# A change to a kernel

A Trainium2 kernel in raw Bass. Each change is traced through the code before it is run; then its result is given, and at the end why.

## The inputs

From the reference program:

~~~python
kernel_name = 'mk_xattn_ffn_d2_seqx_r8_640e4c'
~~~

The reference program's inputs, by name, type and shape:

~~~text
x: float32 [2, 256, 512]
ctx_4096: float32 [2, 512, 512]
mask_1x1xSxS2_ff0: float32 [1, 1, 256, 512]
L0_xattn_x1_scale: float32 [1]
L0_xattn_x1_zp: float32 [1]
L0_xattn_x2_scale: float32 [1]
L0_xattn_x2_zp: float32 [1]
L0_ffn_w_gate: float32 [1376, 512]
L0_ffn_w_up: float32 [1376, 512]
L0_ffn_w_down: float32 [512, 1376]
L1_xattn_q_proj_w: float32 [4096, 512]
L1_xattn_k_proj_w: float32 [1024, 512]
L1_xattn_v_proj_w: float32 [1024, 512]
L1_xattn_o_proj_w: float32 [512, 4096]
L1_xattn_q_norm_w: float32 [128]
L1_xattn_k_norm_w: float32 [128]
L1_ffn_router_w: float32 [512, 16]
L1_ffn_router_b: float32 [16]
L1_ffn_router_bias: float32 [16]
L1_ffn_ew1: float32 [16, 512, 128]
L1_ffn_eb1: float32 [16, 128]
L1_ffn_ew2: float32 [16, 512, 128]
L1_ffn_eb2: float32 [16, 128]
L1_ffn_ew3: float32 [16, 128, 512]
L1_ffn_eb3: float32 [16, 512]
L1_ffn_sw1: float32 [512, 256]
L1_ffn_sb1: float32 [256]
L1_ffn_sw2: float32 [512, 256]
L1_ffn_sb2: float32 [256]
L1_ffn_sw3: float32 [256, 512]
L1_ffn_sb3: float32 [512]
~~~

## The kernel

This version passes the check below. Parts that the changes do not touch are left out, as marked.

~~~python
import concourse.bass as bass
from concourse import mybir
from contextlib import ExitStack
F32 = mybir.dt.float32
F16 = mybir.dt.float16
BF16 = mybir.dt.bfloat16
I32 = mybir.dt.int32
U16 = mybir.dt.uint16
ALU = mybir.AluOpType
ACT = mybir.ActivationFunctionType
AX = mybir.AxisListType
P = 128
B, SQ, D = 2, 256, 512
SKV = 512
TOK, KV = B * SQ, B * SKV
NT = TOK // P
KD = D // P
MT = KV // P
F = 1376
FT = (F + P - 1) // P
QB = 32
NCH = 3 * FT
H, HK, DH = 32, 8, 128
R = H // HK
NE, NS, INTER = 16, 2, 128
EX = NE + NS
# ... lines 27 to 30 left out
SX = 16.0
SW = 64.0
SXW = SX * SW
SINT = 2.0 ** -8
SP = 1024.0
RAW = 7
DQ = 3
# ... lines 38 to 46 left out
        self.eng, self.sem, self.n, self.k = eng, sem, 0, 0
# ... lines 48 to 51 left out
    def link(self, ins):
        self.eng.wait_ge(self.sem, self.mark(ins))
# ... lines 54 to 74 left out
def block_kernel(nc, x, ctx, ctx_t, quant_par, ident_in, ffn_w, kv_w, mask, norm_w, wq, wo,
                 router_w, router_b, moe_w, moe_b, moe_b3, tri_in, out):
    es = ExitStack()
    with es:
# ... lines 79 to 94 left out
        xn = carve(8, (NT, D))
        xt = [carve(16, (KD, TOK), F16), carve(20, (KD, TOK), F16)]
        ct = [carve(24, (KD, KV), F16), carve(32, (KD, KV), F16)]
        kt = carve(40, (2 * HK, KV), F16)
        vv = [carve(72, (MT, HK * DH), F16), carve(88, (MT, HK * DH), F16)]
        ctx_t_raw = carve(88, (KD, KV))
        ctx_raw = carve(150, (MT, D))
        xn_int = carve(8, (NT, D), I32)
        q2 = carve(166, (MT, D), BF16)
        q1 = carve(174, (NT, D), BF16)
        q1t = carve(178, (KD, TOK), BF16)
# ... lines 106 to 108 left out
        kw_raw = carve(126, (KD, D))
# ... lines 110 to 119 left out
        vf = [carve(182, (2, D)), carve(12, (2, D))]
# ... lines 121 to 158 left out
        ones = small("ones", [P], BF16)
# ... lines 160 to 167 left out
        rsum = small("rsum", [NT])
# ... lines 169 to 173 left out
        aqp = small("aqp", [5, 8])
# ... lines 175 to 188 left out
        def cols(v, a, n):
            return v[:, bass.ds(a, n)]
        ps = es.enter_context(nc.psum_tensor("ps", [P, 8, 512], F32))
        def bank(i):
            return one(ps, i)
        def hidden_bank(n, k):
            return bank(k + (4 if n == 0 else 0))
        def key_bank(u):
# ... lines 197 to 202 stand in the diff
        def sem(name):
            assert name not in names
            names.add(name)
            return es.enter_context(nc.semaphore(name))
        in_x, in_par, in_ctx, in_ctt = sem("in_x"), sem("in_par"), sem("in_ctx"), sem("in_ctt")
        in_raw, in_kw, in_mask, in_aq, in_ao = [sem("in_raw0"), sem("in_raw1")], sem("in_kw"), sem("in_mask"), sem("in_aq"), sem("in_ao")
        in_me, in_mp, stored = sem("in_me"), sem("in_mp"), sem("stored")
        own_v, own_a, own_g = sem("own_v"), sem("own_a"), sem("own_g")
        const_g, const_v = sem("const_g"), sem("const_v")
        var_ready, rstd_ready = sem("var_ready"), sem("rstd_ready")
        q_consts, q1_ready, q1t_ps, q1t_ready = sem("q_consts"), sem("q1_ready"), sem("q1t_ps"), sem("q1t_ready")
        q2_ready, col_ps, col_added, x1_ps = sem("q2_ready"), sem("col_ps"), sem("col_added"), sem("x1_ps")
        ctx_scaled = sem("ctx_scaled")
# ... lines 216 to 222 stand in the diff
        k_t, k_out = sem("k_t"), sem("k_out")
        v_ps, v_cp, v_lo = sem("v_ps"), sem("v_cp"), sem("v_lo")
        w_inv, w_div, w_mag, w_rnd, w_deq, w_t, w_hi, w_lo = (sem("w_inv"), sem("w_div"), sem("w_mag"), sem("w_rnd"),
                                                              sem("w_deq"), sem("w_t"), sem("w_hi"), sem("w_lo"))
        f_ps, f_cp = sem("f_ps"), sem("f_cp")
# ... lines 228 to 244 left out
            sem("m_hl"), sem("m_y"), sem("m_x"))
        block = es.enter_context(nc.Block())
        @block.sync
        def _(sp):
            sp.dma_start(xres, x).then_inc(in_x, 16)
# ... lines 250 to 256 stand in the diff
                if n >= 2:
                    sp.wait_ge(in_raw[n % 2], 16 * (n // 2))
                if n >= RAW:
                    sp.wait_ge(w_deq, n - RAW + 1)
                sp.dma_start(raws[n % RAW], ffn_w[:, n]).then_inc(in_raw[n % 2], 16)
            def kw_load(c):
                if c >= 1:
# ... lines 264 to 269 stand in the diff
            ring(RAW)
            kw_load(2)
            for n in range(RAW + 1, NCH):
                ring(n)
                if n == FT + 9:
                    kw_load(3)
            sp.wait_ge(k_ps, 2 * MT)
            sp.dma_start(aq_raw[:, 0], wq[0]).then_inc(in_aq, 16)
            sp.dma_start(ao_raw[:, 0], wo[0]).then_inc(in_ao, 16)
            sp.wait_ge(d_ps, NT)
            sp.dma_start(mk, mask).then_inc(in_mask, 16)
            sp.dma_start(mb[:, :, :], moe_b).then_inc(in_mp, 16)
            sp.dma_start(b3[0:NE + 1, 0], moe_b3).then_inc(in_mp, 16)
            sp.dma_start(rw_raw, router_w).then_inc(in_mp, 16)
            sp.dma_start(rbb, router_b).then_inc(in_mp, 16)
            sp.dma_start(tri, tri_in).then_inc(in_mp, 16)
            def load_q(g):
                sp_wait(aw_lo, g * 8 - 4)
                src = wq[g] if isinstance(g, int) else wq[bass.ds(g, 1)].squeeze(0)
                sp.dma_start(aq_raw[:, 0], src).then_inc(in_aq, 16)
            def load_o(g):
                sp_wait(aw_lo, g * 8)
                src = wo[g] if isinstance(g, int) else wo[bass.ds(g, 1)].squeeze(0)
                sp.dma_start(ao_raw[:, 0], src).then_inc(in_ao, 16)
            def load_experts(e):
                if e >= 1:
                    sp.wait_ge(in_me, 16 * e)
                sp.dma_start(me_raw[:, e], moe_w[expert_at(e)]).then_inc(in_me, 16)
# ... lines 298 to 305 left out
            def expert_weights(e):
# ... lines 307 to 309 left out
                src = moe_w[w] if isinstance(w, int) else moe_w[bass.ds(w, 1)].squeeze(0)
                sp.dma_start(one(me_raw, e % ER), src).then_inc(in_me, 16)
            plain_loop(sp, ER, EX - 1, expert_weights)
            expert_weights(EX - 1)
            for t in range(NT):
                sp.wait_ge(m_x, (sums(EX - 1) - 1) * NT + t + 1)
                sp.dma_start(out[:, t], xres[:, t]).then_inc(stored, 16)
            sp.wait_ge(stored, 16 * NT)
        @block.gpsimd
        def _(g):
            own = Chain(g, own_g)
            g.memset(nh[:, :], -0.5).then_inc(const_g, 1)
            g.memset(ones[:, :], 1.0).then_inc(const_g, 1)
            g.wait_ge(const_g, 1)
            def rstd(k, lo=0, hi=NT):
# ... lines 325 to 333 stand in the diff
                g.tensor_scalar(kw_raw[:, k], kw_raw[:, k], SW, 1.0, ALU.mult, ALU.mult).then_inc(kw_sc, 1)
            def kw_low(c, k):
# ... lines 336 to 346 stand in the diff
                s = one(dsi, n % SC).unsqueeze(2).broadcast_to([P, D // QB, QB])
                g.tensor_tensor(v, v, s, ALU.mult).then_inc(w_div, 1)
            def scale_back(n):
                g.wait_ge(w_rnd, n + 1)
                v = raws[n % RAW].rearrange("p (a b) -> p a b", b=QB)
                s = one(dsc, n % SC).unsqueeze(2).broadcast_to([P, D // QB, QB])
                if n >= DQ:
                    g.wait_ge(w_t, n - DQ + 1)
                g.tensor_tensor(deq[:, n % DQ].rearrange("p (a b) -> p a b", b=QB), v, s, ALU.mult).then_inc(w_deq, 1)
            def weights(n):
                if n + 3 < NCH:
                    scale_back(n + 3)
                if n + 5 < NCH:
                    divide(n + 5)
# ... lines 361 to 367 stand in the diff
                if u >= 2:
                    g.wait_ge(k_nm, u - 1)
                g.tensor_tensor(rk[:, u % 2], ss[:, u % 2], nh[:, 0:R], ALU.pow).then_inc(k_rs, 1)
            def k_low(u):
# ... lines 372 to 409 stand in the diff
                    weights(1 + k)
            for j in range(1, 5):
                weights(2 * j + 2)
# ... lines 413 to 419 stand in the diff
                    kw_scale(3, 0)
                    kw_scale(3, 1)
                weights(2 * j + 12)
# ... lines 423 to 429 stand in the diff
            assert 17 + KD == 2 * FT - 1
            weights(2 * FT - 1)
            weights(2 * FT)
            for i in range(1, FT - 1):
# ... lines 434 to 439 left out
            for u in range(4, 2 * MT):
                k_pow(u)
                k_low(u - 1)
            k_low(2 * MT - 1)
            def attention_split(g_, part, half, between=None):
                pieces = []
                for k in (2 * half, 2 * half + 1):
                    src = (aq_raw, ao_raw)[part][:, 0, k * D:(k + 1) * D]
                    lo, hi = (cols(one(w, g_ % 2), k * D, D) for w in ((aq, ao)[part][1], (aq, ao)[part][0]))
                    pieces.append((k, src, lo, hi))
                    if k == 0:
                        wait_apart(g, (in_aq, in_ao)[part], (g_ + 1) * 16, (const_g, 2))
                    g.tensor_scalar(src, src, SW, 1.0, ALU.mult, ALU.mult).then_inc(aw_sc, 1)
                if between:
                    between()
                for k, src, lo, hi in pieces:
                    g.wait_ge(aw_hi, g_ * 8 + part * 4 + k + 1)
                    g.tensor_tensor(lo, src, hi, ALU.subtract).then_inc(aw_lo, 1)
# ... lines 458 to 488 left out
            def low_in(e, q):
                g.wait_ge(m_hi_in, e + 1)
                g.tensor_tensor(me[1][:, q, 0:2 * D], one(me_raw, e % ER)[:, 0:2 * D], me[0][:, q, 0:2 * D],
                                ALU.subtract).then_inc(m_lo_in, 1)
            def low_out(e, q):
                g.wait_ge(m_hi_out, e + 1)
                g.tensor_tensor(me[1][:, q, 2 * D:3 * D], one(me_raw, e % ER)[:, 2 * D:3 * D],
                                me[0][:, q, 2 * D:3 * D], ALU.subtract).then_inc(m_lo_out, 1)
            attention_step(HK - 1, 1, False)
            rstd(2, 0, 1)
            attention_step(HK - 1, 2, False)
            rstd(3, 1, 2)
            attention_step(HK - 1, 3, False)
            low_in(0, 0)
            rstd(4, 2, 3)
            low_out(0, 0)
            low_in(1, 1)
            rstd(5, 3, 4)
# ... lines 507 to 513 left out
        def _(a):
            def copy(out_, in_, scale=1.0, bias=0.0):
                return a.activation(out_, in_, ACT.Copy, scale=scale, bias=bias)
            a.wait_ge(in_ctx, 16)
            a.wait_ge(q_consts, 1)
# ... lines 519 to 539 stand in the diff
                a.activation(xres[:, t], xres[:, t], ACT.Identity, bias=rsum[:, t:t + 1], scale=1.0).then_inc(row_added, 1)
            def hidden_high(n, scale):
                for k in range(KD):
                    a.wait_ge(xt_ps, KD * n + k + 1)
                    copy(xt[0][:, k], hidden_bank(n, k), scale).then_inc(xt_hi, 1)
            def round_weights(n):
                w = raws[n % RAW]
                a.wait_ge(w_div, n + 1)
                copy(w, w, SW, MAGIC).then_inc(w_mag, 1)
                a.wait_ge(w_mag, n + 1)
                copy(w, w, 1.0, -MAGIC).then_inc(w_rnd, 1)
            def v_out(u):
                c, m = u // MT, u % MT
                src = bank(2 + u % 2)
                a.wait_ge(v_ps, u + 1)
# ... lines 555 to 561 stand in the diff
                    a.wait_ge(k_ms, u - 1)
                a.activation(sq0[:, u % 2], key_bank(u), ACT.Square).then_inc(k_sq, 1)
            def k_high(u):
                a.wait_ge(k_rs, u + 1)
                if u >= 1:
# ... lines 567 to 569 left out
                for h in range(R):
                    ins = copy(kn0[:, 0, h * DH:(h + 1) * DH], key_bank(u)[:, h * DH:(h + 1) * DH],
# ... lines 572 to 576 left out
                copy(ks[:, u % 2, :, 0:DH], quarters(kn0[:, 0])).then_inc(k_hi, 1)
            def key_out(u):
                c, m = u // MT, u % MT
                a.wait_ge(k_t, u + 1)
                copy(kt[:, 2 * R * c:2 * R * (c + 1), m * P:(m + 1) * P],
                     key_bank(u).bitcast(F16).rearrange("p (a b) -> p a b", b=P)).then_inc(k_out, 1)
            def weight_high(n):
                a.wait_ge(w_t, n + 1)
# ... lines 585 to 608 stand in the diff
            def tile_turn(n, dst):
                weight_high(n + 2)
                if n + 4 < NCH:
                    round_weights(n + 4)
                tile_out(n, dst)
# ... lines 614 to 626 stand in the diff
                a.wait_ge(g_dq, i + 1)
                a.activation(sig[:, i % 2], gateq[:, i], ACT.Sigmoid, scale=aqp[:, 2, 3:4]).then_inc(own_a, 1)
                a.wait_ge(own_a, i + 1)
                copy(s16[:, i % SB], sig[:, i % 2], 65536.0).then_inc(s_y, 1)
            weight_high(2 * FT + 2)
            round_weights(2 * FT + 4)
            a.activation(warm[:, :], nh[:, 0:1], ACT.Sigmoid)
            a.wait_ge(par_ready, 3)
            a.wait_ge(v_lo, 2 * MT)
            for i in range(FT):
# ... lines 637 to 639 left out
                if 0 < i < FT - 2:
                    weight_high(2 * FT + i + 2)
                if 0 < i < FT - 4:
                    round_weights(2 * FT + i + 4)
# ... lines 644 to 651 left out
            for u in range(4, 2 * MT):
                if u + 2 < 2 * MT:
# ... lines 654 to 656 left out
                if u < 2 * MT - 1:
                    k_high(u)
                key_out(u - 1)
            def attention_high(g_, part, k):
                n = g_ * 8 + part * 4 + k
                a.wait_ge(aw_sc, n + 1)
                copy(cols(one((aq, ao)[part][0], g_ % 2), k * D, D),
                     (aq_raw, ao_raw)[part][:, 0, k * D:(k + 1) * D]).then_inc(aw_hi, 1)
            def out_high(i):
                a.wait_ge(o_int, i + 1)
                copy(one(og[0], i), one(gateq, i), SINT).then_inc(o_hi, 1)
            out_high(0)
            out_high(1)
            k_high(2 * MT - 1)
# ... lines 671 to 673 left out
            key_out(2 * MT - 1)
            def tile_high(t):
                a.wait_ge(h_ps, t + 1)
                copy(xt[0][:, :, t * P:(t + 1) * P], quarters(bank(6 + t % 2)), SX).then_inc(h_hi, 1)
# ... lines 678 to 680 left out
            def q_high(u):
                a.wait_ge(a_qt, u + 1)
                copy(qt[0], quarters(bank(5)), nws[:, 0:1]).then_inc(a_qh, 1)
            def o_high(u):
                a.wait_ge(a_o, u + 1)
                copy(ot[0], quarters(bank(6)), 1.0 / SP).then_inc(a_oh, 1)
            def p_high(u, h):
# ... lines 688 to 690 left out
                copy(pt[0][:, :, h * P:(h + 1) * P], quarters(bank(h))).then_inc(a_ph, 1)
# ... lines 692 to 729 left out
            def scale(e):
                wait_apart(a, in_me, (e + 1) * 16, (in_ctt, 16))
                copy(one(me_raw, e % ER), one(me_raw, e % ER), SW).then_inc(m_sc, 1)
            def high_in(e, q):
                if not isinstance(e, int) or e >= 2:
                    wait_apart(a, m_h, (e - 1) * 2, (in_ctt, 16))
                wait_apart(a, m_sc, e + 1, (in_ctt, 16))
                copy(me[0][:, q, 0:2 * D], one(me_raw, e % ER)[:, 0:2 * D]).then_inc(m_hi_in, 1)
            def high_out(e, q):
                if not isinstance(e, int) or e >= 2:
                    wait_apart(a, m_y, sums(e - 2) * NT, (in_ctt, 16))
                wait_apart(a, m_sc, e + 1, (in_ctt, 16))
                copy(me[0][:, q, 2 * D:3 * D], one(me_raw, e % ER)[:, 2 * D:3 * D]).then_inc(m_hi_out, 1)
# ... lines 743 to 747 left out
            def expert_high(t):
                a.wait_ge(xe_ps, t + 1)
                copy(xt[0][:, :, t * P:(t + 1) * P], quarters(bank(4 + t % 2)), SX).then_inc(xe_hi, 1)
# ... lines 751 to 762 left out
            def gates_out():
                a.wait_ge(g_t, 1)
                copy(gt[0:NE + 1, 0], bank(1)[0:NE + 1, :]).then_inc(g_c, 1)
# ... lines 766 to 771 left out
            def expert_step(j, s, sigmoid_done=False, between=None):
# ... lines 773 to 780 left out
                copy(ht[0][:, q], hv[:, q], 2.0 ** -16).then_inc(m_hh, 1)
# ... lines 782 to 803 left out
        def _(pe):
# ... lines 805 to 810 left out
            for k in range(KD):
                for t in range(NT):
                    mm = pe.transpose(bank(k).bitcast(BF16)[:, t * P:(t + 1) * P], q1[:, t, k * P:(k + 1) * P],
                                      identb[:, :])
                mm.then_inc(q1t_ps, 1)
            pe.wait_ge(const_g, 2)
            for b in range(B):
                pe.wait_ge(q2_ready, b + 1)
                for k in range(KD):
                    mm = pe.matmul(bank(6 + b), ones[:, :], q2[:, b * KD + k], start=k == 0, stop=k == KD - 1)
                mm.then_inc(col_ps, 1)
# ... lines 822 to 828 stand in the diff
                for k in range(KD):
                    mm = pe.matmul(bank((4, 5, 0, 1)[t]), q1t[:, k, t * P:(t + 1) * P], q2[:, t // 2 * KD + k],
                                   start=k == 0, stop=k == KD - 1)
                mm.then_inc(x1_ps, 1)
            def spread(k):
# ... lines 834 to 838 left out
            def hidden_transposes(n):
                for t in range(NT):
                    pe.wait_ge(xn_ready, t + 1)
                    for k in range(KD):
                        mm = pe.transpose(hidden_bank(n, k)[:, t * P:(t + 1) * P], xn[:, t, k * P:(k + 1) * P], ident[:, :])
                        if t == NT - 1:
                            mm.then_inc(xt_ps, 1)
            def weight_transposes(n):
# ... lines 847 to 849 left out
                for k in range(KD):
                    mm = pe.transpose(weight_bank(n)[:, k * P:(k + 1) * P], deq[:, n % DQ, k * P:(k + 1) * P], ident[:, :])
                mm.then_inc(w_t, 1)
            def kv_product(c, m, dst):
                for k in range(KD):
                    lhs = [cols(h[:, k], m * P, P) for h in ct]
                    rhs = [cols(one(h, c), k * D, D) for h in kw]
                    mm = product(dst, lhs, rhs, k == 0, k == KD - 1)
                return mm
# ... lines 859 to 864 stand in the diff
            def k_unit(u):
                c, m = u // MT, u % MT
                pe.wait_ge(kw_lo, KD * (KW // 2 + c + 1))
# ... lines 868 to 885 stand in the diff
                    mm = pe.transpose(key_bank(u).bitcast(F16)[:, i * P:(i + 1) * P],
                                      ks[:, u % 2].rearrange("p a b -> p (a b)")[:, i * P:(i + 1) * P], identh[:, :])
                mm.then_inc(k_t, 1)
            def tile(base, i, odd):
# ... lines 890 to 894 left out
                for k in range(KD):
                    lhs = [cols(one(h, i), k * P, P) for h in wf]
                    mm = product(bank(odd), lhs, [h[:, k] for h in xt], k == 0, k == KD - 1)
                mm.then_inc(f_ps, 1)
            pe.wait_ge(xt_lo, KD)
            for i in range(3):
                tile(0, i, i % 2)
# ... lines 902 to 913 stand in the diff
            pe.wait_ge(f_cp, 2 * FT)
            pe.wait_ge(w_lo, 2 * FT)
            for u in range(4):
                k_unit(u)
# ... lines 918 to 926 left out
            for u in range(6, 2 * MT):
# ... lines 928 to 930 left out
            for u in range(2 * MT - 3, 2 * MT):
                key_transposes(u)
            def down(i, t, first=False, last=False):
                lhs = [cols(one(h, i), t * P, P) for h in og]
# ... lines 935 to 939 left out
            def down_tile(t):
                for i in range(FT - LATE, FT):
                    pe.wait_ge(o_lo, i + 1)
                    mm = down(i, t, last=i == FT - 1)
                mm.then_inc(d_ps, 1)
            def tile_transposes(t):
# ... lines 946 to 948 left out
                for k in range(KD):
                    mm = pe.transpose(bank(6 + t % 2)[:, k * P:(k + 1) * P], xn[:, t, k * P:(k + 1) * P], ident[:, :])
                mm.then_inc(h_ps, 1)
            pe.wait_ge(w_lo, NCH)
            pe.wait_ge(k_out, 2 * MT - 3)
            down_chunk(0, first=True)
            plain_loop(pe, 1, FT - LATE, down_chunk)
            pe.wait_ge(k_out, 2 * MT)
# ... lines 957 to 961 left out
            def q_unit(j, s):
# ... lines 963 to 970 left out
                for k in range(KD):
                    rhs = [cols(one(h, par_), k * D, D) for h in aq]
                    mm = product(bank(4), [h[:, k, t * P:(t + 1) * P] for h in xt], rhs, k == 0, k == KD - 1)
                mm.then_inc(a_q, 1)
            def q_transposes(u):
# ... lines 976 to 978 left out
                for h in range(R):
                    mm = pe.transpose(bank(5)[:, h * P:(h + 1) * P], qn[:, 0, h * P:(h + 1) * P], ident[:, :])
                mm.then_inc(a_qt, 1)
            def scores(j, s):
                u, grp, b = 4 * j + s, j + s // 4, s % 4 // 2
                pe.wait_ge(a_ql, u + 1)
                for h in range(R):
# ... lines 986 to 989 left out
                    rhs = [cols(one(kt, 2 * (grp) + i), b * SKV, SKV) for i in range(2)]
                    product(bank(h), [w[:, h] for w in qt], rhs, True, True).then_inc(a_s, 1)
            def values(j, s):
# ... lines 993 to 998 left out
                for k in range(KD):
                    lhs = [cols(w[:, b * KD + k], grp * DH, DH) for w in vv]
                    mm = product(bank(6), lhs, [w[:, k] for w in pt], k == 0, k == KD - 1)
                mm.then_inc(a_o, 1)
            def p_transposes(u):
                for h in range(R):
                    pe.wait_ge(a_p, 4 * u + h + 1)
                    for k in range(KD):
                        mm = pe.transpose(bank(h)[:, k * P:(k + 1) * P], sc[:, h, k * P:(k + 1) * P], ident[:, :])
                    mm.then_inc(a_pt, 1)
            def project(j, s):
# ... lines 1010 to 1015 left out
                for h in range(R):
                    rhs = [cols(one(w, par_), h * D, D) for w in ao]
                    mm = product(bank(7), [w[:, h] for w in ot], rhs, h == 0, h == R - 1)
                mm.then_inc(a_y, 1)
# ... lines 1020 to 1044 left out
            def expert_transposes(t):
# ... lines 1046 to 1048 left out
                for k in range(KD):
                    mm = pe.transpose(bank(4 + t % 2)[:, k * P:(k + 1) * P], xn[:, t, k * P:(k + 1) * P], ident[:, :])
                mm.then_inc(xe_ps, 1)
            def hidden(e, q, pieces=((0, TOK),)):
# ... lines 1053 to 1055 left out
                for lo, hi in pieces:
                    for i in range(2):
                        if (not isinstance(e, int) or e >= 4) and i == 1:
                            pe.wait_ge(g_c, 1)
                        for k in range(KD):
                            lhs = [w[:, q, i * D + k * P:i * D + (k + 1) * P] for w in me]
                            mm = product(bank(2 * q + i)[:, lo:hi], lhs, [h[:, k, lo:hi] for h in xt], k == 0, k == KD - 1)
                        if hi == TOK:
                            mm.then_inc(m_h, 1)
# ... lines 1065 to 1083 left out
            def router():
                pe.wait_ge(r_ws, 2)
                for t in range(NT):
                    for k in range(KD):
                        for i in range(2):
                            for w in range(2):
                                mm = pe.matmul(bank(7)[:, t * NE:(t + 1) * NE], xt[i][:, k, t * P:(t + 1) * P], rw[w][:, k],
                                               start=k + i + w == 0, stop=k == KD - 1 and i + w == 2)
                mm.then_inc(r_ps, 1)
# ... lines 1093 to 1114 left out
            for t in range(NT):
                mm = pe.transpose(bank(1)[0:NE + 1, t * P:(t + 1) * P], gts[:, t, 1:EX], ident[:, :])
            mm.then_inc(g_t, 1)
# ... lines 1118 to 1128 left out
        def _(v):
# ... lines 1130 to 1132 left out
            def ts(out_, x_, s1, o1, s2=None, o2=ALU.bypass):
                return v.tensor_scalar(out_, x_, s1, s2, o1, o2)
# ... lines 1135 to 1144 left out
            ts(nws[:, 0:1], nws[:, 0:1], SW / DH ** 0.5, ALU.mult).then_inc(const_v, 1)
            inv1, inv2, w1, w2, s12, c1, c2, k1 = (pc[:, i:i + 1] for i in range(8))
            own.mark(v.reciprocal(pc[:, 0:2], par[:, 0:2]))
            own.mark(ts(pc[:, 2:4], par[:, 2:4], -1.0, ALU.mult, 128.0, ALU.add))
# ... lines 1149 to 1151 left out
            ts(k1, w1, float(D), ALU.mult).then_inc(q_consts, 1)
            v.wait_ge(q_consts, 1)
            def norm_var(lo=0, hi=NT):
                ts(ve[:, lo:hi], mv[:, lo:hi, 1], EPS, ALU.add).then_inc(var_ready, 1)
            def block_maxima(n):
                v.wait_ge(in_raw[n % 2], 16 * (n // 2 + 1))
                src = raws[n % RAW].rearrange("p (a b) -> p a b", b=QB)
                return own.mark(v.tensor_reduce(one(dsc, n % SC), src, AX.X, ALU.max, apply_absolute_value=True))
            def pair_scales(n):
# ... lines 1161 to 1163 left out
                own.link(ts(both[0], both[0], SW / 7.0, ALU.mult, SW * TINY, ALU.max))
                v.reciprocal(both[1], both[0]).then_inc(w_inv, 1)
            def weight_low(n):
                v.wait_ge(w_hi, n + 1)
                tt(wf[1][:, n % WS], weight_bank(n), wf[0][:, n % WS], ALU.subtract).then_inc(w_lo, 1)
# ... lines 1169 to 1177 left out
            own.link(ts(rq[:, :], rs[:, :], inv1, ALU.mult))
            for t in range(NT):
                own.mark(ts(xn[:, t], xres[:, t], mv[:, t, 0:1], ALU.subtract, rq[:, t:t + 1], ALU.mult))
            own.wait(own.n)
            own.link(ts(flat(xn), flat(xn), par[:, 2:3], ALU.add, MAGIC, ALU.add))
            own.link(ts(flat(xn), flat(xn), MAGIC, ALU.max, MAGIC + 255.0, ALU.min))
            ts(flat(q1), flat(xn), MAGIC + 128.0, ALU.subtract).then_inc(q1_ready, 1)
            for b in range(B):
                half = flat(ctx_raw[:, b * KD:(b + 1) * KD])
                v.wait_ge(ctx_scaled, b + 1)
                own.mark(ts(half, half, MAGIC, ALU.add, MAGIC, ALU.max))
            own.wait(own.n)
            for b in range(B):
                half = flat(ctx_raw[:, b * KD:(b + 1) * KD])
                ts(flat(q2[:, b * KD:(b + 1) * KD]), half, MAGIC + 255.0, ALU.min, MAGIC + 128.0, ALU.subtract)\
                    .then_inc(q2_ready, 1)
            for t in range(NT):
# ... lines 1195 to 1201 stand in the diff
                v.wait_ge(x1_ps, t + 1)
                own.link(stt(xres[:, t], bank((4, 5, 0, 1)[t]), s12, xres[:, t], ALU.mult, ALU.add))
                own.link(v.bn_stats(st6[:, t], xres[:, t]))
                own.link(v.bn_aggr(mv[:, t], st6[:, t]))
            norm_var()
# ... lines 1207 to 1210 left out
            def normalise(k):
                v.wait_ge(rstd_ready, k + 1)
                for t in range(NT):
                    i = ts(xn[:, t], xres[:, t], mv[:, t, 0:1], ALU.subtract, rs[:, t:t + 1], ALU.mult)
# ... lines 1215 to 1217 left out
            def extrema(src, col):
                own.mark(v.tensor_reduce(mm2[:, 0, bass.ds(col, 1)], src, AX.X, ALU.max))
                own.mark(v.tensor_reduce(mm2[:, 1, bass.ds(col, 1)], src, AX.X, ALU.min, negate=True))
            for t in range(NT):
                extrema(xn[:, t], t)
            own.wait(own.n)
            def parameters(k, n, factor):
# ... lines 1225 to 1228 left out
                yinv, hi, s, s4, inv, z = (aqp[:, k, i:i + 1] for i in (0, 2, 3, 4, 5, 6))
                own.link(ts(ext[:, :], bank(7)[:, P:P + 2], 0.0, ALU.max, factor, ALU.mult))
                own.link(tt(s, ext[:, 0:1], ext[:, 1:2], ALU.add))
                own.link(ts(s, s, 1.0 / QMAX, ALU.mult, TINY, ALU.max))
                own.link(v.reciprocal(inv, s))
                own.link(ts(z, ext[:, 1:2], inv, ALU.mult, MAGIC, ALU.add))
                own.mark(ts(yinv, inv, factor, ALU.mult))
                own.mark(ts(s4, s, 4.0, ALU.mult))
                stt(hi, top_code[:, :], z, zero_code[:, :], ALU.subtract, ALU.max).then_inc(par_ready, 1)
                own.wait(own.n)
# ... lines 1239 to 1251 stand in the diff
                    v.wait_ge(k_rs, u - 1)
                ms = one(ss, u % 2)
                own.link(v.tensor_reduce(ms, quarters(one(sq0, u % 2)), AX.X, ALU.add))
                ts(ms, ms, 1.0 / (DH * SX * SX), ALU.mult, EPS * SW * SW, ALU.add).then_inc(k_ms, 1)
            def weights(n, between=None):
# ... lines 1257 to 1260 left out
                if n + 2 < NCH:
                    weight_low(n + 2)
                if n + 7 < NCH and (n % 2 == 0 or n + 7 == NCH - 1):
                    pair_scales(n + 7)
            def integer(dst, src, k):
                return ts(dst, src, aqp[:, k, 0:1], ALU.mult, aqp[:, k, 2:3], ALU.min)
# ... lines 1267 to 1273 left out
                own.wait(own.n)
            def up_after(i):
                v.wait_ge(f_cp, i + 1)
                extrema(one(up, i), i)
            def gate_after(i):
# ... lines 1279 to 1290 stand in the diff
            parameters(2, FT, 1.0)
            own.link(ts(aqp[:, 2, 7:8], aqp[:, 2, 3:4], 2.0 ** -16, ALU.mult))
            def gate_front(i):
                integer(gateq[:, i], gate[:, i], 2).then_inc(g_dq, 1)
            def gated(i):
# ... lines 1296 to 1316 left out
            parameters(3, FT, aqp[:, 2, 7:8])
            own.link(tt(aqp[:, 3, 7:8], aqp[:, 3, 3:4], aqp[:, 1, 3:4], ALU.mult))
# ... lines 1319 to 1333 left out
            parameters(4, FT, aqp[:, 3, 7:8])
            def out_int(i):
                integer(gateq[:, i], gate[:, i], 4).then_inc(o_int, 1)
            def out_low(i):
                v.wait_ge(o_hi, i + 1)
                stt(og[1][:, i], gateq[:, i], SINT, og[0][:, i], ALU.mult, ALU.subtract).then_inc(o_lo, 1)
            out_int(0)
            out_int(1)
            k_mean(2 * MT - 1)
# ... lines 1343 to 1346 left out
            def tile_sum(t):
                v.wait_ge(d_ps, t + 1)
                stt(xres[:, t], bank(t), aqp[:, 4, 4:5], xres[:, t], ALU.mult, ALU.add).then_inc(h_out, 1)
# ... lines 1350 to 1352 left out
                ts(ve[:, t:t + 1], mv[:, t, 1:2], EPS, ALU.add).then_inc(h_var, 1)
            def tile_norm(t):
                v.wait_ge(h_rs, t + 1)
                ts(xn[:, t], xres[:, t], mv[:, t, 0:1], ALU.subtract, rs[:, t:t + 1], ALU.mult).then_inc(h_nm, 1)
            def tile_low(t):
                v.wait_ge(h_hi, t + 1)
                piece = [w[:, :, t * P:(t + 1) * P] for w in xt]
                stt(piece[1], quarters(bank(6 + t % 2)), SX, piece[0], ALU.mult, ALU.subtract).then_inc(h_lo, 1)
# ... lines 1361 to 1368 left out
            def q_mean(u):
                v.wait_ge(a_sq, u + 1)
                own.link(v.tensor_reduce(ss[:, 0], quarters(sqa[:, 0]), AX.X, ALU.add))
                ts(ss[:, 0], ss[:, 0], 1.0 / DH, ALU.mult, EPS * SXW * SXW, ALU.add).then_inc(a_ms, 1)
# ... lines 1373 to 1378 left out
            def q_low(u):
                v.wait_ge(a_qh, u + 1)
                stt(qt[1], quarters(bank(5)), nws[:, 0:1], qt[0], ALU.mult, ALU.subtract).then_inc(a_ql, 1)
            def o_low(u):
                v.wait_ge(a_oh, u + 1)
                stt(ot[1], quarters(bank(6)), 1.0 / SP, ot[0], ALU.mult, ALU.subtract).then_inc(a_ol, 1)
            def add_out(j, s):
                t = s % 4
                v.wait_ge(a_y, 4 * j + s + 1)
                stt(xres[:, t], bank(7), 1.0 / SXW, xres[:, t], ALU.mult, ALU.add).then_inc(a_x, 1)
            def score_min(j, s, h):
# ... lines 1390 to 1393 left out
                v.tensor_tensor_reduce(sc[:, h], bank(h), mk[:, t % 2], -1.0 / SXW, 3.0e38, ALU.add, ALU.min,
                                       mneg[:, h:h + 1]).then_inc(a_sm, 1)
            def p_low(u, h):
                v.wait_ge(a_ph, 4 * u + h + 1)
                tt(pt[1][:, :, h * P:(h + 1) * P], quarters(bank(h)), pt[0][:, :, h * P:(h + 1) * P], ALU.subtract)\
# ... lines 1399 to 1436 left out
            own.link(ts(flat(mk), flat(mk), SXW, ALU.mult))
# ... lines 1438 to 1452 left out
            own.mark(ts(flat(mbs[:, :, :]), flat(mb[:, :, :]), SXW, ALU.mult))
            own.mark(ts(b3[0:NE + 1, 0], b3[0:NE + 1, 0], SXW, ALU.mult))
            own.link(ts(flat(rw_raw), flat(rw_raw), SW, ALU.mult))
            v.tensor_copy(flat(rw[0]), flat(rw_raw)).then_inc(r_ws, 1)
            v.wait_ge(r_ws, 1)
            tt(flat(rw[1]), flat(rw_raw), flat(rw[0]), ALU.subtract).then_inc(r_ws, 1)
            attention_step(HK - 1, 2)
            def expert_norm(k, lo, hi):
                v.wait_ge(rstd_ready, k + 1)
                for t in range(lo, hi):
                    ts(xn[:, t], xres[:, t], mv[:, t, 0:1], ALU.subtract, rs[:, t:t + 1], ALU.mult).then_inc(xe_ready, 1)
            def expert_low(t):
                v.wait_ge(xe_hi, t + 1)
                piece = [w[:, :, t * P:(t + 1) * P] for w in xt]
                stt(piece[1], quarters(bank(4 + t % 2)), SX, piece[0], ALU.mult, ALU.subtract).then_inc(xe_lo, 1)
# ... lines 1468 to 1480 left out
            own.link(v.tensor_reduce(order, tri[:, :, :], AX.X, ALU.add))
            own.link(ts(order, order, -1.0, ALU.mult, float(NE), ALU.add))
            expert_low(3)
            def expert_hidden(j, s):
                e, q = 2 * j + s, s % 2
                v.wait_ge(m_sg, e + 1)
                stt(hu[:, q], bank(2 * q), mbs[:, 0, bass.ds(expert_at(e), 1)], sg[:, q], ALU.add, ALU.mult).then_inc(m_u, 1)
                v.wait_ge(m_u, e + 1)
                v.wait_ge(m_h, 2 * e + 2)
                stt(hv[:, q], bank(2 * q + 1), mbs[:, 1, bass.ds(expert_at(e), 1)], hu[:, q], ALU.add, ALU.mult)\
                    .then_inc(m_v, 1)
            def expert_step(j, s, hidden_done=False):
# ... lines 1493 to 1496 left out
                stt(ht[1][:, q], hv[:, q], 2.0 ** -16, ht[0][:, q], ALU.mult, ALU.subtract).then_inc(m_hl, 1)
# ... lines 1498 to 1502 left out
            own.link(stt(lg, bank(7)[:, 0:NT * NE].rearrange("p (a b) -> p a b", a=NT), 1.0 / SXW, rb, ALU.mult, ALU.add))
            own.link(v.tensor_reduce(lmax, lg, AX.X, ALU.max))
            tt(lg, lg, over(lmax, NE), ALU.subtract).then_inc(r_sub, 1)
            expert_hidden(0, 1)
            v.wait_ge(r_exp, 1)
            own.link(v.tensor_reduce(lsum, lg, AX.X, ALU.add))
            own.link(v.reciprocal(linv, lsum))
            own.link(tt(score, lg, over(linv, NE), ALU.mult))
            own.link(tt(score, score, rbias, ALU.add))
            expert_step(0, 1, True)
            def ranks(dst, src, n):
                ra, rb_ = (w[:, :, 0:n * n].rearrange("p t (a b) -> p t a b", a=n) for w in (rt_a, rt_b))
                mine = src.unsqueeze(3).broadcast_to([P, NT, n, n])
                other = src.unsqueeze(2).broadcast_to([P, NT, n, n])
# ... lines 1517 to 1520 left out
                own.link(tt(ra, ra, rb_, ALU.add))
                own.link(v.tensor_reduce(dst, ra, AX.X, ALU.add))
            own.link(v.tensor_reduce(flat(gmax), flat(score).rearrange("p (a b) -> p a b", b=4), AX.X, ALU.max))
            ranks(keep, gmax, 4)
            own.link(ts(keep, keep, 2.0, ALU.is_lt))
            own.link(ts(kbig, keep, -1.0, ALU.add, 1.0e30, ALU.mult))
# ... lines 1527 to 1531 left out
            own.link(tt(groups(masked), groups(masked), spread4(kbig), ALU.add))
            def expert_add(j, s):
                e = 2 * j + s
                for t in range(NT):
                    v.wait_ge(m_y, (sums(e) - 1) * NT + t + 1)
                    stt(xres[:, t], bank(4 + t), gsc[:, t, bass.ds(expert_at(e), 1)], xres[:, t], ALU.mult, ALU.add)\
                        .then_inc(m_x, 1)
            expert_add(0, 0)
            def best(src, dst):
                own.link(v.tensor_reduce(top, src, AX.X, ALU.max))
                own.link(tt(dst, src, over(top, NE), ALU.is_equal))
# ... lines 1543 to 1549 left out
            own.link(stt(masked, rank, -4.0e30, masked, ALU.mult, ALU.add))
            best(masked, second)
            own.link(tt(rank, rank, second, ALU.add))
            own.link(tt(gts[:, :, NS:EX], score, rank, ALU.mult))
            ts(gsc[:, :, NS:EX], gts[:, :, NS:EX], 1.0 / SXW, ALU.mult).then_inc(gates_ready, 1)
# ... lines 1555 to 1557 left out
            for t in range(NT):
                v.wait_ge(m_y, sums(2) * NT + t + 1)
                stt(xres[:, t], bank(4 + t), 1.0 / SXW, xres[:, t], ALU.mult, ALU.add).then_inc(m_x, 1)
# ... lines 1561 to 1569 left out
def kernel(**inputs):
# ... lines 1571 to 1579 left out
    ctx = rows(get["ctx_4096"].reshape(KV, D), MT)
    ctx_t = rows(get["ctx_4096"].reshape(KV, D).T, KD)
# ... lines 1582 to 1608 left out
    tri = every(np.tril(np.ones((NE, NE), np.float32), -1))
    given = dict(x=x, ctx=ctx, ctx_t=ctx_t, quant_par=quant_par, ident_in=ident, ffn_w=ffn_w, kv_w=kv_w,
# ... lines 1611 to 1622 left out
~~~

## The check

Each version is built for the chip and then run in the instruction-level simulator with its race detector on. The run must end, and the outputs must be finite and agree with the reference within bounds. A version can fail by a data race, a semaphore race, a deadlock, NaN or inf, wrong values, a read of memory that it has not written, or a refusal by the build. The simulator fills memory that was never written with NaN and refuses most reads of bytes that still belong to an earlier tile.

## Change 1, to the kernel above

~~~diff
--- before.py
+++ after.py
@@ -197,6 +197,10 @@
             return bank((6, 0, 1, 4, 5)[u % KB])
         def weight_bank(n):
             return bank((0 if n < 2 else 4 if n < 2 * FT else 2) + n % 2)
+        def tokens(w, i):
+            return w[:, :, i * (KV // 4):(i + 1) * (KV // 4)]
+        def value_copy(u):
+            return vf[0 if u < MT + 6 else 1][:, u % 2]
         def quarters(v):
             return v.rearrange("p (a b) -> p a b", a=4)
         names = set()
@@ -216,7 +220,9 @@
         row_ps, row_terms, row_added = sem("row_ps"), sem("row_terms"), sem("row_added")
         ext_ready, ext_t, row_ready, ext_b = sem("ext_ready"), sem("ext_t"), sem("row_ready"), sem("ext_b")
         par_ready = sem("par_ready")
+        x_int, in_ctt2 = sem("x_int"), sem("in_ctt2")
         xn_ready, xt_ps, xt_hi, xt_lo = sem("xn_ready"), sem("xt_ps"), sem("xt_hi"), sem("xt_lo")
+        kw_whole = sem("kw_whole")
         ct_sc, ct_hi, ct_lo, kw_sc, kw_hi, kw_lo = sem("ct_sc"), sem("ct_hi"), sem("ct_lo"), sem("kw_sc"), sem("kw_hi"), sem("kw_lo")
         k_ps, k_sq, k_ms, k_rs, k_nm, k_hi, k_lo = (sem("k_ps"), sem("k_sq"), sem("k_ms"), sem("k_rs"),
                                                     sem("k_nm"), sem("k_hi"), sem("k_lo"))
@@ -250,7 +256,6 @@
             for t, s in ((par, quant_par), (ident, ident_in), (nw, norm_w)):
                 sp.dma_start(t[:, :], s).then_inc(in_par, 16)
             sp.dma_start(ctx_raw, ctx).then_inc(in_ctx, 16)
-            sp.dma_start(ctx_t_raw, ctx_t).then_inc(in_ctt, 16)
             def sp_wait(s, value):
                 wait_apart(sp, s, value, (in_x, 16))
             def ring(n):
@@ -264,6 +269,9 @@
                     sp.wait_ge(kw_lo, KD * c)
                 sp.dma_start(kw_raw, kv_w[(c + 2) % KW]).then_inc(in_kw, 16)
             kw_load(0)
+            for i in range(2):
+                half = slice(i * KV // 2, (i + 1) * KV // 2)
+                sp.dma_start(ctx_t_raw[:, :, half], ctx_t[:, :, half]).then_inc((in_ctt, in_ctt2)[i], 16)
             for n in range(RAW):
                 ring(n)
             kw_load(1)
@@ -325,9 +333,9 @@
                 g.wait_ge(var_ready, k + 1)
                 g.tensor_tensor(rs[:, lo:hi], ve[:, lo:hi], nh[:, lo:hi], ALU.pow).then_inc(rstd_ready, 1)
             rstd(0)
-            def ct_low(k):
-                g.wait_ge(ct_hi, k + 1)
-                g.tensor_tensor(ct[1][:, k], ctx_t_raw[:, k], ct[0][:, k], ALU.subtract).then_inc(ct_lo, 1)
+            def ct_low(i):
+                g.wait_ge(ct_hi, i + 1)
+                g.tensor_tensor(tokens(ct[1], i), tokens(ctx_t_raw, i), tokens(ct[0], i), ALU.subtract).then_inc(ct_lo, 1)
             def kw_scale(c, k):
                 if k == 0:
                     g.wait_ge(in_kw, 16 * (c + 1))
@@ -336,11 +344,6 @@
                 g.wait_ge(kw_hi, KD * c + k + 1)
                 g.tensor_tensor(kw[1][:, c % 2, k * D:(k + 1) * D], kw_raw[:, k], kw[0][:, c % 2, k * D:(k + 1) * D],
                                 ALU.subtract).then_inc(kw_lo, 1)
-            def kw_split(c):
-                for k in range(KD):
-                    kw_scale(c, k)
-                for k in range(KD):
-                    kw_low(c, k)
             def divide(n):
                 g.wait_ge(w_inv, n // 2 + 1)
                 v = raws[n % RAW].rearrange("p (a b) -> p a b", b=QB)
@@ -361,7 +364,7 @@
             def v_low(u):
                 g.wait_ge(v_cp, u + 1)
                 c, m = u // MT, u % MT
-                g.tensor_tensor(cols(vv[1][:, m], c * D, D), vf[c][:, u % 2], cols(vv[0][:, m], c * D, D),
+                g.tensor_tensor(cols(vv[1][:, m], c * D, D), value_copy(u), cols(vv[0][:, m], c * D, D),
                                 ALU.subtract).then_inc(v_lo, 1)
             def k_pow(u):
                 g.wait_ge(k_ms, u + 1)
@@ -372,38 +375,35 @@
                 g.wait_ge(k_hi, u + 1)
                 g.tensor_tensor(ks[:, u % 2, :, DH:2 * DH], quarters(kn0[:, 0]), ks[:, u % 2, :, 0:DH],
                                 ALU.subtract).then_inc(k_lo, 1)
-            ct_low(0)
-            for k in range(KD):
-                kw_scale(0, k)
-            for k in range(1, KD):
-                ct_low(k)
             for k in range(KD):
                 kw_low(0, k)
-            rstd(1)
-            divide(0)
-            divide(1)
-            v_low(0)
-            for k in range(KD):
-                kw_scale(1, k)
-            divide(2)
-            v_low(1)
+            for i in range(4):
+                ct_low(i)
             kw_low(1, 0)
             kw_low(1, 1)
-            v_low(2)
-            scale_back(0)
+            rstd(1)
+            g.wait_ge(ct_lo, 4)
+            v_low(0)
             kw_low(1, 2)
             kw_low(1, 3)
+            divide(0)
+            v_low(1)
+            divide(1)
+            v_low(2)
+            divide(2)
+            scale_back(0)
             v_low(3)
             scale_back(1)
+            divide(3)
             v_low(4)
-            divide(3)
+            scale_back(2)
             v_low(5)
             v_low(6)
-            scale_back(2)
-            for u in range(MT - 1, MT + 1):
-                v_low(u)
             divide(4)
+            v_low(7)
+            v_low(8)
             weights(0)
+            v_low(MT + 1)
             for k in range(KD):
                 kw_scale(2, k)
                 if k < KD - 1:
@@ -413,7 +413,7 @@
                 kw_low(2, j - 1)
                 if j < 4:
                     weights(2 * j + 3)
-                v_low(MT + j)
+                v_low(MT + 1 + j)
             for j in range(3):
                 weights(2 * j + 11)
                 if j == 2:
@@ -423,7 +423,8 @@
                 if j == 2:
                     kw_scale(3, 2)
                     kw_scale(3, 3)
-                v_low(MT + 5 + j)
+                if j < 2:
+                    v_low(MT + 6 + j)
             for k in range(KD):
                 weights(17 + k)
                 kw_low(3, k)
@@ -519,21 +520,29 @@
             for b in range(B):
                 half = ctx_raw[:, b * KD:(b + 1) * KD]
                 a.activation(half, half, ACT.Identity, bias=par[:, 3:4], scale=pc[:, 1:2]).then_inc(ctx_scaled, 1)
-            a.wait_ge(in_ctt, 16)
-            for k in range(KD):
-                copy(ctx_t_raw[:, k], ctx_t_raw[:, k], SX).then_inc(ct_sc, 1)
-                a.wait_ge(ct_sc, k + 1)
-                copy(ct[0][:, k], ctx_t_raw[:, k]).then_inc(ct_hi, 1)
+            def kw_scale(c):
+                a.wait_ge(in_kw, 16 * (c + 1))
+                copy(kw_raw.rearrange("p a b -> p (a b)"), kw_raw.rearrange("p a b -> p (a b)"), SW).then_inc(kw_whole, 1)
             def kw_high(c, pieces=range(KD)):
                 for k in pieces:
-                    a.wait_ge(kw_sc, KD * c + k + 1)
-                    if c >= 2:
+                    if c < 2:
+                        a.wait_ge(kw_whole, c + 1)
+                    else:
+                        a.wait_ge(kw_sc, KD * (c - 2) + k + 1)
                         a.wait_ge(v_ps, (c - 1) * MT)
                     copy(kw[0][:, c % 2, k * D:(k + 1) * D], kw_raw[:, k]).then_inc(kw_hi, 1)
+            def ct_high(i):
+                a.wait_ge((in_ctt, in_ctt2)[i // 2], 16)
+                copy(tokens(ctx_t_raw, i), tokens(ctx_t_raw, i), SX).then_inc(ct_sc, 1)
+                a.wait_ge(ct_sc, i + 1)
+                copy(tokens(ct[0], i), tokens(ctx_t_raw, i)).then_inc(ct_hi, 1)
+            kw_scale(0)
+            kw_high(0)
             for k in range(KD):
                 a.wait_ge(q1t_ps, k + 1)
                 copy(q1t[:, k], bank(k).bitcast(BF16)[:, 0:TOK]).then_inc(q1t_ready, 1)
-            kw_high(0)
+            for i in range(4):
+                ct_high(i)
             a.wait_ge(row_terms, 1)
             for t in range(NT):
                 a.wait_ge(col_added, t + 1)
@@ -555,7 +564,7 @@
                 copy(cols(vv[0][:, m], c * D, D), src, 1.0 / SW)
                 if u >= 2:
                     a.wait_ge(v_lo, u - 1)
-                copy(vf[c][:, u % 2], src, 1.0 / SW).then_inc(v_cp, 1)
+                copy(value_copy(u), src, 1.0 / SW).then_inc(v_cp, 1)
             def k_square(u):
                 a.wait_ge(k_ps, u + 1)
                 if u >= 2:
@@ -585,24 +594,30 @@
                 if n >= WS:
                     a.wait_ge(f_ps, n - WS + 1)
                 copy(wf[0][:, n % WS], weight_bank(n)).then_inc(w_hi, 1)
+            def x_fraction(t):
+                a.wait_ge(x_int, t + 1)
+                copy(xn[:, t], xn_int[:, t], SINT).then_inc(xn_ready, 1)
+            kw_scale(1)
+            kw_high(1)
             v_out(0)
+            v_out(1)
             round_weights(0)
-            v_out(1)
+            v_out(2)
             round_weights(1)
-            kw_high(1, [0, 1])
-            v_out(2)
-            kw_high(1, [2, 3])
+            v_out(3)
             round_weights(2)
-            v_out(3)
             v_out(4)
-            weight_high(0)
+            round_weights(3)
             v_out(5)
             v_out(6)
+            for t in range(NT):
+                x_fraction(t)
+            v_out(7)
+            weight_high(0)
             hidden_high(0, 1.0)
             weight_high(1)
-            round_weights(3)
-            v_out(MT - 1)
             v_out(MT)
+            v_out(MT + 1)
             def tile_out(n, dst):
                 a.wait_ge(f_ps, n + 1)
                 copy(dst[:, n % FT], bank(n % 2), aqp[:, 0, 4:5]).then_inc(f_cp, 1)
@@ -614,13 +629,13 @@
             for n in range(FT):
                 tile_turn(n, up)
                 if n >= 4 and n % 2 == 0:
-                    v_out(MT + n // 2 - 1)
+                    v_out(MT + n // 2)
                 if 3 <= n < 3 + KD:
                     kw_high(2, [n - 3])
             for n in range(FT, 2 * FT):
                 tile_turn(n, gate)
-                if n in (FT + 1, FT + 3, FT + 5):
-                    v_out(MT + 5 + (n - FT) // 2)
+                if n in (FT + 1, FT + 3):
+                    v_out(MT + 6 + (n - FT) // 2)
                 if FT + 6 <= n < FT + 6 + KD:
                     kw_high(3, [n - FT - 6])
             def gate_sigmoid(i):
@@ -822,7 +837,7 @@
             pe.wait_ge(q1t_ready, KD)
             for t in range(NT):
                 for k in range(KD):
-                    mm = pe.matmul(bank(2)[:, t:t + 1], q1t[:, k, t * P:(t + 1) * P], ones[:, 0:1],
+                    mm = pe.matmul(bank(3)[:, t:t + 1], q1t[:, k, t * P:(t + 1) * P], ones[:, 0:1],
                                    start=k == 0, stop=k == KD - 1)
             mm.then_inc(row_ps, 1)
             for t in range(NT):
@@ -859,6 +874,10 @@
             def v_unit(u):
                 c, m = u // MT, u % MT
                 pe.wait_ge(kw_lo, KD * (c + 1))
+                if u < MT:
+                    pe.wait_ge(ct_lo, m // 2 + 1)
+                if u == 1:
+                    pe.wait_ge(row_terms, 1)
                 if u >= 2:
                     pe.wait_ge(v_cp, u - 1)
                 kv_product(c, m, bank(2 + u % 2)).then_inc(v_ps, 1)
@@ -868,18 +887,16 @@
                 if u >= KB:
                     pe.wait_ge(k_out, u - KB + 1)
                 kv_product(c, m, key_bank(u)).then_inc(k_ps, 1)
-            pe.wait_ge(ct_lo, KD)
-            pe.wait_ge(row_terms, 1)
-            for u in range(4):
+            for u in range(6):
                 v_unit(u)
             spread(0)
-            for u in range(4, MT - 1):
+            for u in range(6, MT):
                 v_unit(u)
             weight_transposes(0)
             weight_transposes(1)
             hidden_transposes(0)
-            v_unit(MT - 1)
             v_unit(MT)
+            v_unit(MT + 1)
             def key_transposes(u):
                 pe.wait_ge(k_lo, u + 1)
                 for i in range(2 * R):
@@ -902,12 +919,12 @@
             for j in range(1, FT // 2):
                 for i in (2 * j + 1, 2 * j + 2):
                     tile(0, i, i % 2)
-                v_unit(MT + j)
+                v_unit(MT + 1 + j)
             spread(1)
             for i in range(FT):
                 tile(FT, i, (FT + i) % 2)
-                if i in (1, 3, 5):
-                    v_unit(MT + 5 + i // 2)
+                if i in (1, 3):
+                    v_unit(MT + 6 + i // 2)
             pe.wait_ge(v_cp, 2 * MT)
             weight_transposes(2 * FT + 2)
             spread(2)
@@ -1195,7 +1212,7 @@
                 v.wait_ge(col_ps, t // 2 + 1)
                 stt(xres[:, t], bank(6 + t // 2), c1, xres[:, t], ALU.mult, ALU.add).then_inc(col_added, 1)
             v.wait_ge(row_ps, 1)
-            own.link(ts(rsum[:, :], bank(2)[:, 0:NT], k1, ALU.add))
+            own.link(ts(rsum[:, :], bank(3)[:, 0:NT], k1, ALU.add))
             ts(rsum[:, :], rsum[:, :], c2, ALU.mult).then_inc(row_terms, 1)
             for t in range(NT):
                 v.wait_ge(row_added, t + 1)
@@ -1239,13 +1256,11 @@
                 v.wait_ge(par_ready, k + 1)
             parameters(0, NT, 1.0)
             for t in range(NT):
-                own.link(ts(xn_int[:, t], xn[:, t], aqp[:, 0, 0:1], ALU.mult, aqp[:, 0, 2:3], ALU.min))
-                ts(xn[:, t], xn_int[:, t], SINT, ALU.mult).then_inc(xn_ready, 1)
+                ts(xn_int[:, t], xn[:, t], aqp[:, 0, 0:1], ALU.mult, aqp[:, 0, 2:3], ALU.min).then_inc(x_int, 1)
             def hidden_low(n, scale):
                 for k in range(KD):
                     v.wait_ge(xt_hi, KD * n + k + 1)
                     stt(xt[1][:, k], hidden_bank(n, k), scale, xt[0][:, k], ALU.mult, ALU.subtract).then_inc(xt_lo, 1)
-            hidden_low(0, 1.0)
             def k_mean(u):
                 v.wait_ge(k_sq, u + 1)
                 if u >= 2:
@@ -1279,12 +1294,13 @@
                 v.wait_ge(f_cp, FT + i + 1)
                 extrema(one(gate, i), i)
                 integer(one(upq, i), one(up, i), 1).then_inc(u_q, 1)
-            weight_low(0)
-            weight_low(1)
             for n in range(4, 6):
                 block_maxima(n)
             pair_scales(5)
             block_maxima(6)
+            weight_low(0)
+            hidden_low(0, 1.0)
+            weight_low(1)
             with_tiles(0, up_after)
             parameters(1, FT, 1.0)
             with_tiles(FT, gate_after)
~~~

### Trace

1. Hunks in diff order.
- Helpers `tokens(w, i)` (a quarter of KV) and `value_copy(u)` (vf[0] for u < MT + 6, else vf[1]).
- New semaphores `x_int`, `in_ctt2`, `kw_whole`.
- SP: the `ctx_t_raw` load moves after `kw_load(0)` and splits into two halves.
- GpSimd: `ct_low` by token quarter; `kw_split` removed; `v_low` reads `value_copy`; prologue reordered; `v_low` indices shifted by one.
- ScalarE: `kw_scale(c)` for c = 0, 1, `kw_high` waits changed, `ct_high(i)`, `x_fraction(t)`, `v_out` order shifted.
- TensorE: row sums go to bank 3; `v_unit` gains waits; `spread(0)` follows six units; unit indices shift.
- VectorE: reads bank 3; the `xn_int` step no longer scales; `hidden_low` moves after block maxima.

2. Sizes. KV = 1024, MT = 8, KD = 4, NT = 4, FT = 11, NCH = 33. `tokens` covers 256 tokens, so tile m lies in quarter m // 2. `v_unit` waits `ct_lo, m // 2 + 1`: m = 0 waits 1, m = 3 waits 2, m = 7 waits 4. Units 8 and above follow unit 7 in the PE queue, so all four quarters are ready. The two DMAs cover tokens 0..511 and 512..1023; `ct_high` waits `(in_ctt, in_ctt2)[i // 2]`, so i = 0, 1 use the first and i = 2, 3 the second. One semaphore per DMA, as the Trainium skill's DMA page asks, and each waits for the full 16.

3. Does `vv[1]` overwrite live context? `ctx_t_raw` is 4*1024*4 = 16 KiB at 88, exactly `vv[1]`. GpSimd runs `ct_low(0..3)`, then `g.wait_ge(ct_lo, 4)`, then `v_low(0)`. The Trainium skill's GPSIMD page warns that consecutive Pool instructions are no barrier between cores; this explicit wait closes the hazard. ScalarE's reads of the raw context are covered by `ct_hi`, on which each `ct_low` waited.

4. The kw ring. For c = 0, `kw_load(0)` gives in_kw 16, ScalarE scales all of `kw_raw`, increments kw_whole to 1, and `kw_high(0)` waits 1. `kw_low(0, k)` waits kw_hi k + 1. SP reloads after kw_lo 4. For c = 1 the values are 32, 2, kw_hi 5..8, kw_lo 8. For c = 2, GpSimd's `kw_scale` is the first to increment `kw_sc`, so `KD * (c - 2) + k + 1` gives 1..4, and 5..8 for c = 3. `kw_split` has no printed caller left. The 2-D view of `kw_raw` is contiguous and legal on ScalarE.

5. Bank 3 for the row sums. The q1 transposes fill banks 0..3 and ScalarE copies them; PE waits `q1t_ready, KD` before the row matmuls, so bank 3 is free. `v_unit(0)` writes bank 2, whose reader is also covered by q1t_ready. `v_unit(1)` writes bank 3 and waits `row_terms, 1`, raised after VectorE's linked read of bank 3. The x1 products use banks 4, 5, 0, 1 and column sums 6, 7, so neither meets bank 2 or 3.

6. Can the prologue deadlock before `spread(0)`? `v_unit(5)` needs v_cp 4, i.e. `v_out(3)`. ScalarE puts `round_weights(0)` and `round_weights(1)` before it, needing w_div 2. `divide(0)` and `divide(1)` both need w_inv 1 only. The old order also needed `divide(0)` before its fourth v_unit (v_cp 2 stood before `round_weights(0)` in part); is w_inv 1 available before `parameters(0)`? The printed block maxima after it start at 4, so 0..3 come earlier. The lines calling them are omitted.
`v_out(3)` also needs v_lo 2: `v_low(1)` sits before `divide(1)`. `v_low(0)` needs rstd(1), which needs var_ready 2; VectorE reaches it through row_added and x1_ps, with no need of V. `kw_low(1, 0)` needs `kw_high(1)`, after the row additions and independent of rstd(1). No cycle.

7. Correction to step 6: the old `v_out(1)` stood after `round_weights(0)`, and old `v_unit(3)` needed v_cp 2, so the old spread really did depend on w_inv 1. That value must therefore arrive before `parameters(0)`. Only the second round is new, and it needs the same value.

8. Middle of the prologue. `round_weights(2)` needs `divide(2)`, after `v_low(2)`: v_cp 3 is done. `v_out(4)` needs v_lo 3: done. `round_weights(3)` needs `divide(3)`, after scale_back(0), v_low(3), scale_back(1): w_rnd 2 and v_cp 4 stand. `v_out(5)` needs v_lo 4, `v_out(6)` v_lo 5, both reached; unit 6 follows spread(0). `x_fraction` waits for x_int, raised by VectorE after `parameters(0)`. `v_out(7)` needs v_lo 6; scale_back(2) has w_rnd 3. PE then runs weight transposes 0 and 1, hidden transposes, unit 8 (v_cp 7) and unit 9 (v_cp 8). `v_out(9)` needs v_lo 8, past `divide(4)`, which needs w_inv 3 from `pair_scales(5)`; VectorE now issues that before `weight_low(0)`. `weights(0)` needs w_rnd 4 and w_t 1: both met. `kw_scale(2, 0)` needs in_kw 48, behind ring(7), which needs w_deq 1: met.

9. VectorE order `weight_low(0)`, `hidden_low(0)`, `weight_low(1)` matches ScalarE's `weight_high(0)`, `hidden_high(0)`, `weight_high(1)`. PE waits xt_lo 4 before tiles. Banks 4..7 (hidden) and 0, 1 (weights) do not meet v banks 2, 3.

10. `x_fraction`: int32 in, fp32 out over the same bytes, scale 2^-8, element by element in one instruction. x_int t + 1 orders it after VectorE; xn_ready then orders PE. `out_high` has a similar SINT copy. ScalarE computes in fp32 (Trainium skill, ScalarE), and a code of this size is exact.

11. V count. PE: 0..7, 8, 9, then 9 + j for j = 1..4 gives 10..13, then 14 and 15 at i = 1, 3. ScalarE: n = 4, 6, 8, 10 give 10..13; n = 12, 14 give 14, 15. GpSimd: 0..9, 10..13, 14, 15. All sixteen once, in the same order.

12. `value_copy`: does vf[0] at 182..186 KiB now clash for u = 8..13? The carves of `up`, `gate` and others are omitted. Reuse within vf[0] waits `v_lo, u - 1`. If `gate` starts there, `gate[:, 0]` is written at n = 11 after `round_weights(15)`, whose `divide(15)` is in `weights(10)`, after `v_low(12)`; `gate[:, 1]` follows `divide(16)` in `weights(11)`, after `v_low(13)`. That closes too. An overlap with `up` cannot be excluded from the printed lines. At the crossover, vf[1] lies in `xn`, read last by transposes that `hidden_high` awaited.

13. Weighing: every printed count, bank and wait closes. The riskiest new access is `v_low(0)` into `vv[1]` over raw context, closed by `g.wait_ge(ct_lo, 4)`; next is the longer life of vf[0], partly unseen. The forecast is a pass, with a data race as the leftover risk.

Verdict before the run: it passes the check (chance of passing: 80 in 100).

### Result

The version passed the check. It also gave the right result on a Trainium2 chip.

## Why change 1 passed

A near version failed with a semaphore race:

~~~text
SemaphoreRace: Activation (I-1082) waits for semaphore $103 in_ctt >= 16, which can be met by SP (I-58) (incremented it to 16) and also by SP (I-59) (incremented it to 32): on hardware the wait may pass after either.
~~~

From that version to this one:

~~~diff
--- before.py
+++ after.py
@@ -221,5 +221,5 @@
         ext_ready, ext_t, row_ready, ext_b = sem("ext_ready"), sem("ext_t"), sem("row_ready"), sem("ext_b")
         par_ready = sem("par_ready")
-        x_int = sem("x_int")
+        x_int, in_ctt2 = sem("x_int"), sem("in_ctt2")
         xn_ready, xt_ps, xt_hi, xt_lo = sem("xn_ready"), sem("xt_ps"), sem("xt_hi"), sem("xt_lo")
         kw_whole = sem("kw_whole")
@@ -272,5 +272,5 @@
             for i in range(2):
                 half = slice(i * KV // 2, (i + 1) * KV // 2)
-                sp.dma_start(ctx_t_raw[:, :, half], ctx_t[:, :, half]).then_inc(in_ctt, 16)
+                sp.dma_start(ctx_t_raw[:, :, half], ctx_t[:, :, half]).then_inc((in_ctt, in_ctt2)[i], 16)
             for n in range(RAW):
                 ring(n)
@@ -533,5 +533,5 @@
                     copy(kw[0][:, c % 2, k * D:(k + 1) * D], kw_raw[:, k]).then_inc(kw_hi, 1)
             def ct_high(i):
-                a.wait_ge(in_ctt, 16 * (i // 2 + 1))
+                a.wait_ge((in_ctt, in_ctt2)[i // 2], 16)
                 copy(tokens(ctx_t_raw, i), tokens(ctx_t_raw, i), SX).then_inc(ct_sc, 1)
                 a.wait_ge(ct_sc, i + 1)
~~~

The place where this could most easily have broken is the split of the context load. The change issues two DMAs from SP with no wait between them:

`sp.dma_start(ctx_t_raw[:, :, half], ctx_t[:, :, half]).then_inc((in_ctt, in_ctt2)[i], 16)`

Each half has its own semaphore, and `ct_high` waits with `a.wait_ge((in_ctt, in_ctt2)[i // 2], 16)`. For i = 0, 1 only the first half can meet the wait, and for i = 2, 3 only the second.

The near version put both increments on `in_ctt` and waited for `16 * (i // 2 + 1)`. Its message says that Activation's wait for `in_ctt >= 16` can be met by SP (I-58) or by SP (I-59). These are likely the first- and second-half loads, since the versions differ only in those lines.

The rule comes from the message and from the Trainium skill's DMA page: DMAs on one queue need not land in the order of issue, and two in flight on one semaphore let a wait pass before the earlier one has landed. There `ct_high(0)` could scale tokens not yet landed. That harm on a chip was not run.

The later waits `(in_ctt, 16)` through `wait_apart` still name a semaphore that reaches 16.

The trace in hindsight. The forecast was right. Step 2 decided it: one semaphore per half, full 16 each.

Step 5 holds: its bank numbers recount correctly, and `row_terms` closes bank 3.

Step 3 omits that the second-half load also precedes `v_low(0)`; `ct_lo` 4 implies it through `ct_high(2)` and `ct_high(3)`.

Step 6 is false where it says that v_cp 2 stood before `round_weights(0)` in part: the old `v_out(1)` came after `round_weights(0)`, as step 7 corrects.

Steps 6 and 7 rested on omitted calls for the early block maxima, and step 12 on omitted carves of `up` and `gate`. The pass settles both doubts for the simulator: no deadlock, and no race in vf[0]. The trace named no fault.

To carry over. When one DMA is split into several that are in flight together, check that each part a consumer waits for separately has its own semaphore, waited to the full 16, rather than rising thresholds on a shared one.
